# A change to a kernel

A Trainium2 kernel in Tile for eight cores. Each change is traced through the code before it is run; then its result is given, and at the end why.

## The inputs

From the reference program:

~~~python
kernel_name = 'mk_rec_standalone_d1_rec_r8_c379e7'
_drawn_inputs = setup_float32
def setup_float32(seed: int=0):
    np.random.seed(seed)
    _w = jnp.asarray
    def _rec_inputs():
        import jax
        import jax.numpy as jnp
        _rk = jax.random.key(0)
        r_x = -0.000292821 + 1.00034 * jax.random.normal(jax.random.fold_in(_rk, 1), (512, 64, 32), jnp.float32)
        return r_x
    r_x = _rec_inputs()
    def _L0_rec_setup():
        import jax, jax.numpy as jnp
        import numpy as np
        B, F, E = (256, 64, 32)
        H1, H2 = (64, 64)
        def _cin_layer(x0, hidden, W, b, n_fields, h_prev):
            Wr = W.reshape(W.shape[0], n_fields, h_prev)
            z = jnp.einsum('ofh,bef,beh->boe', Wr, x0, hidden) + b[:, None]
            return jax.nn.relu(z)
        key = jax.random.key(0)
        k_x, k_w1, k_b1, k_w2, k_b2 = jax.random.split(key, 5)
        x = jax.random.normal(k_x, (B, F, E), dtype=jnp.float32)
        lim1 = float(np.sqrt(6.0 / (F * F + 2 * H1)))
        W1 = jax.random.uniform(k_w1, (2 * H1, F * F), jnp.float32, -lim1, lim1)
        b1 = jnp.zeros((2 * H1,), jnp.float32)
        lim2 = float(np.sqrt(6.0 / (F * H1 + H2)))
        W2 = jax.random.uniform(k_w2, (H2, F * H1), jnp.float32, -lim2, lim2)
        b2 = jnp.zeros((H2,), jnp.float32)
        return {'x': x, 'W1': W1, 'b1': b1, 'W2': W2, 'b2': b2}
    _L0_rec_all = _L0_rec_setup()
    _L0_rec_in = {k: v for k, v in _L0_rec_all.items() if k in ('W1', 'b1', 'W2', 'b2')}
    del _L0_rec_all
    return {'r_x': r_x, 'L0_rec_W1': _L0_rec_in['W1'], 'L0_rec_b1': _L0_rec_in['b1'], 'L0_rec_W2': _L0_rec_in['W2'], 'L0_rec_b2': _L0_rec_in['b2']}
def setup_float32(seed=0):
    import zlib
    import numpy as np
    out = dict(_drawn_inputs(seed))
    spreads = {'L0_rec_b1': (0.0, 0.1), 'L0_rec_b2': (0.0, 0.1)}
    factors = {}
    for name, (base, spread) in spreads.items():
        noise = np.random.default_rng([zlib.crc32(name.encode()), seed]).standard_normal(out[name].shape)
        drawn = base * np.exp(spread * noise) if base else spread * noise
        out[name] = jnp.asarray(drawn.astype(out[name].dtype))
    for name, factor in factors.items():
        out[name] = (out[name] * factor).astype(out[name].dtype)
    return out
def setup_inputs():
    return {k: jnp.asarray(v).astype(jnp.bfloat16) for k, v in setup_float32(0).items()}
~~~

## The kernel

This version passes the check below.

~~~python
import contextlib
import numpy as np
import ml_dtypes
import concourse.bass as bass
from concourse import mybir
ALU = mybir.AluOpType
AF = mybir.ActivationFunctionType
BF = mybir.dt.bfloat16
F32 = mybir.dt.float32
X_AX = mybir.AxisListType.X
SQ_UV = []
P_UV = [(0, 1), (0, 2), (0, 3), (1, 2), (1, 3), (2, 3)]
SIZES = (16, 16, 16, 16)
NC_ = len(SIZES)
OFF = [sum(SIZES[:c]) for c in range(NC_)]
NP_ = 2 * len(P_UV)
NS = 2 * len(SQ_UV) + 5
L1, L2, L3, LD = NS - 5, NS - 3, NS - 2, NS - 1
NT = NP_ + NS
JMIN = min(v for _, v in P_UV)
NJ = 4 - JMIN
SQ_NAMES = [f"sq{u}{v}{k}" for u, v in SQ_UV for k in range(2)] + ["L1a", "L1b", "L2", "L34", "D"]
ORDER = """
    x0zm x0a i2 xs2 idn S_L1 w1:s cent EF EH Ex3 a0_D:v S_small Ex7 Xb_2 Vx3:v Ex0 Vx7:a xs3 Ey3 pmisc Vx0:v Ex4
    ni Vy3:a s0_L34 Xa_2 Vx4:v s0_L1a a0_L34 Y_2 s0_L1b pr0_03:v a0_L1a Ey2 Ex5 a0_L1b s0_L2 g_L1:v g_L2:p Ey1
    g_L3:v Vy2:a Tq0 gp_23:p Vy1:v Wq0:a TL2 z1_0_L1a Vx5:v WL2:a z1_0_L1b gp_12:p a0_L2 z1_0_L34 gp_03:v Ex1 Y_3
    gp_02:v z1_0_L2 Vx1:a pr0_02:p Td gp_13:v Xb_3 gp_01:v Tp2 Wd pr0_13:v Ex2 Xa_3 Tp0 z1_0_D xs1 Wp2:v Wp0:a
    Ex6 Tp4 x0_2 pr0_12:v Vx6:a pr0_01:p z1_0_p030 z1_0_p020 w2 Wp4:a pr2_12:v z1_0_p031 z1_0_p121 Vx2:a x0_3
    z1_0_p131 pr2_23:v z1_0_p130 z1_0_p021 pr0_23:v z1_2_p231 pr2_01:p z1_0_p120 pr2_02:v z1_0_p010 z1_0_p230
    pr2_03:v z1_0_p011 z1_0_p231 z1_2_p021 pr2_13:v r1_0 z1_2_p121 z1_2_p031 z1_2_p230 Eh0_3 Eh0_0 pr3_03:v
    pr3_12:p Eh0_2 Xb_1 Vh0_0:a Eh0_1 pr3_02:v z1_2_p120 Vh0_3:a Xa_1 z1_2_p030 pr3_23:v Vh0_2:a z1_2_p011 Y_1
    s2_2 a3_D:v Vh0_1:a pr3_01:p s2_0 pr3_13:v x0_1 a2_D:a z1_3_p120 Q0_3:v zb_0 a2_L2 z1_2_p010 z1_2_p131 a2_L1b
    z1_2_p130 z1_2_L2 a2_L34 Q0_0:v z1_2_p020 Q0_7:p z1_2_L1b a2_L1a z1_2_L34 z1_2_D z1_2_L1a Q0_4:v z1_3_p131
    r1_2 s3_2 z1_3_p121 a3_L34 Q0_2:v hs_2 T2 z1_3_p020 W2:a z1_3_L34 a3_L2 z1_3_p231 pr1_12:v z1_3_p030 s1_2
    pr1_23:v s1_0 pr1_03:p z1_1_p120 a1_L1b a1_D:v hl_2 z1_1_p231 Q0_6:v z1_1_p121 a1_L2 z1_1_p230 a1_L1a
    z1_1_L1b z1_1_L2 a1_L34 pr1_13:v z1_1_D z1_1_L1a bc2 pr1_01:p z1_1_p031 pr1_02:v z1_1_p131 z1_1_p130 Q0_5:v
    z1_1_L34 z1_1_p021 z1_1_p020 z1_1_p030 Q2_6:v z1_3_p010 Q2_7:p z1_1_p010 z1_1_p011 z2_0_3 r1_1 Q0_1:v z2_0_0
    hs_1 z2_0_4 Q2_4:v z2_0_1 z2_0_7 Q2_2:v z1_3_L2 z1_3_p011 z1_3_p021 hl_1 Q2_5:p s3_0 Q2_0:v z1_3_p031 a3_L1a
    z1_3_p230 z1_3_D a3_L1b z1_3_L1a Q2_1:v z2_0_2 z1_3_L1b z1_3_p130 Q2_3:v z2_0_6 r1_3 z2_0_5 hs_3 Q1_4:v zb_2
    z2_2_6 r2_0:a Q1_2:p z2_2_0 Q1_3:v z2_2_7 z2_2_3 hl_3 z2_2_2 Q1_1:v z2_2_4 z2_2_1 Q1_6:v z2_2_5 s1 Q1_0:p
    Q1_7:v r2_2:a e_2 e_0 Q1_5:v zb_1 m_2:a s1c:a z2_1_3 m_0:a s1m z2_1_7 s1k:a Q3_6:v z2_1_5 z2_1_4 Q3_1:v
    z2_1_2 bz_2 bz_0 Q3_3:p z2_1_0 Q3_7:v z2_1_6 o_0 z2_1_1 o_2 Q3_4:v zb_3 z2_3_1 r2_1:a e_1 z2_3_6 m_1:a Q3_2:v
    z2_3_4 z2_3_7 Q3_0:v z2_3_2 bz_1 bz_4 z2_3_3 Q3_5:v o_1 z2_3_0 o_4 z2_3_5 r2_3:a e_3 m_3:a bz_3 o_3
""".split()
def input_shard_spec():
    return {"r_x": (("core_a", "core_b", "hbm"), None, None)}
def _pairs():
    sq = [[(8 * a + u + 4 * k, 4 * b + v) for a in range(8) for b in range(16)] for u, v in SQ_UV for k in range(2)]
    l1 = [(4 * k + u, 32 + 4 * kk + u) for u in range(4) for k in range(8) for kk in range(8)]
    l2 = [(32 * g + 4 * k + u, 32 * g + 16 + 4 * kk + u)
          for g in range(2) for u in range(4) for k in range(4) for kk in range(4)]
    l3 = [(16 * g + 4 * k + u, 16 * g + 8 + 4 * kk + u)
          for k in range(2) for u in range(4) for g in range(4) for kk in range(2)]
    l4 = [(8 * g + u, 8 * g + u + 4) for u in range(4) for g in range(8)]
    return sq + [l1[:128], l1[128:], l2, l3 + l4]
def _tables():
    c = np.zeros((128, LD, 64), np.float32)
    for t, prs in enumerate(_pairs()):
        for p, (f, h) in enumerate(prs):
            c[p, t, f] = -1
            c[p, t, h] = -1
    e = np.zeros((128, 4, 16), np.float32)
    for p in range(128):
        for g in range(4):
            e[p, g, 4 * g + p // 32] = 1
    return np.concatenate([c.reshape(128, LD * 64), e.reshape(128, 64)], 1).astype(ml_dtypes.bfloat16)
def _ap(t, off, dims):
    base = t[:, 0:1]
    return bass.AP(base.tensor, base.offset + off, [list(base.ap[0])] + [list(d) for d in dims])
def kernel(tc, ins, outs):
    nc = tc.nc
    x, W1, b1, W2, b2 = (ins[k] for k in ("r_x", "L0_rec_W1", "L0_rec_b1", "L0_rec_W2", "L0_rec_b2"))
    out = outs[0]
    ni_tab = nc.inline_tensor(_tables(), name="ni_tab")
    W = [32 * n for n in SIZES]
    xs = {c: nc.dram_tensor(f"xs{c}", (64, W[c]), BF) for c in range(1, NC_)}
    hs = {c: nc.dram_tensor(f"hs{c}", (64, W[c]), BF) for c in range(1, NC_)}
    DV, PL, AC, PE, SP = nc.vector, nc.gpsimd, nc.scalar, nc.tensor, nc.sync
    ENG = {"a": AC, "v": DV, "p": PL, "s": SP}
    with (
        tc.sbuf_pool(name="one", bufs=1) as one,
        tc.sbuf_pool(name="p3", bufs=3) as p3,
        tc.sbuf_pool(name="qp", bufs=11) as qp,
        tc.psum_pool(name="pa", bufs=5) as pa,
        tc.psum_pool(name="pz", bufs=3) as pz,
        tc.manual_schedule(),
    ):
        x0 = one.tile([128, 2048], BF, name="x0")
        x0z = one.tile([128, W[0]], BF, name="x0z")
        w1 = one.tile([128, 4096], BF, name="w1")
        w2 = one.tile([64, 512], BF, name="w2")
        zz = one.tile([128, 512], BF, name="zz")
        junk = one.tile([128, 1], BF, name="junk")
        w2m = one.tile([128, 256], BF, name="w2m")
        X = [one.tile([128, 8, W[c]], BF, name=f"X{c}") for c in range(NC_)]
        Y = [one.tile([128, NJ, W[c]], BF, name=f"Y{c}") for c in range(NC_)]
        ni = one.tile([128, LD + 1, 64], BF, name="ni")
        bb = one.tile([128, 1], BF, name="bb")
        bias = one.tile([128, 1], F32, name="bias")
        idn = one.tile([128, 128], BF, name="idn")
        i2 = one.tile([128, 64], BF, name="i2")
        EF = one.tile([128, 8, 128], BF, name="EF")
        EH = one.tile([128, 4, 128], BF, name="EH")
        S = one.tile([128, LD, 128], BF, name="S")
        wg = one.tile([128, NT - 1, 128], BF, name="wg")
        w1t = one.tile([128, NT, 128], BF, name="w1t")
        w2t = one.tile([128, 8, 256], BF, name="w2t")
        R1 = one.tile([128, 2048], BF, name="R1")
        b2r = one.tile([1, 64], BF, name="b2r")
        ones = one.tile([1, 128], BF, name="ones")
        ROWS = SIZES + (64,)
        mine = [one.tile([n, 64], BF, name=f"mine{k}") for k, n in enumerate(ROWS)]
        every = [one.tile([n, 8, 64], BF, name=f"every{k}") for k, n in enumerate(ROWS)]
        S1 = one.tile([128, 64], BF, name="S1")
        ps, sq, pr, z1s, z2s, H, Q, R2, cnt = {}, {}, {}, {}, {}, {}, {}, {}, {}
        def bank():
            return pa.tile([128, 512], F32, name="pst", tag="pa")
        def cols(c):
            return slice(32 * OFF[c], 32 * OFF[c] + W[c])
        def evac(eng, dst, src, scale=1.0):
            if eng is AC:
                if scale == 1.0:
                    AC.copy(dst, src)
                else:
                    AC.mul(dst, src, scale)
            elif scale == 1.0:
                DV.tensor_copy(out=dst, in_=src)
            else:
                DV.tensor_scalar(out=dst, in0=src, scalar1=scale, scalar2=None, op0=ALU.mult)
        def xdma(eng, dst, c):
            eng.dma_start(out=dst.rearrange("f (b e) -> f b e", e=32),
                          in_=x[OFF[c]:OFF[c] + SIZES[c]].rearrange("b f e -> f b e"))
        def sel(dst, a, adims, b=None, bdims=None, eng=DV):
            if b is None:
                eng.tensor_copy(out=dst, in_=_ap(i2, a, adims))
            else:
                eng.tensor_tensor(out=dst, in0=_ap(i2, a, adims), in1=_ap(i2, b, bdims), op=ALU.add)
        def consts(n):
            if n == "i2":
                PL.memset(i2[:], 0.0)
                for base in (0, -64):
                    PL.affine_select(out=i2[:], in_=i2[:], compare_op=ALU.not_equal, fill=1.0, base=base,
                                     pattern=[[-1, 64]], channel_multiplier=1)
            elif n == "idn":
                PL.memset(idn[:], 0.0)
                PL.affine_select(out=idn[:], in_=idn[:], compare_op=ALU.not_equal, fill=1.0, base=0,
                                 pattern=[[-1, 128]], channel_multiplier=1)
            elif n == "S_small":
                for g in range(2):
                    sel(S[:, L2, 64 * g:64 * g + 64].rearrange("f (u a b) -> f u a b", u=4, a=4),
                        32 * g, [[1, 4], [4, 4], [0, 4]], 32 * g + 16, [[1, 4], [0, 4], [4, 4]], PL)
                for k in range(2):
                    sel(S[:, L3, 32 * k:32 * k + 32].rearrange("f (u g b) -> f u g b", u=4, g=4),
                        4 * k, [[1, 4], [16, 4], [0, 2]], 8, [[1, 4], [16, 4], [4, 2]], PL)
                sel(S[:, L3, 64:96].rearrange("f (u g) -> f u g", u=4), 0, [[1, 4], [8, 8]], 4, [[1, 4], [8, 8]], PL)
                PL.memset(S[:, L3, 96:128], 0.0)
            elif n == "x0zm":
                DV.memset(x0z[64:128, :], 0.0)
            elif n == "pmisc":
                PL.dma_start(out=bb[:, 0:1], in_=b1[:].unsqueeze(1))
                PL.memset(wg[:, G + L3, 96:128], 0.0)
                PL.memset(w1t[64:128, G + LD, :], 0.0)
                PL.dma_start(out=b2r[:], in_=b2[:].unsqueeze(0))
                PL.memset(ones[:], 1.0)
            elif n == "EH":
                sel(EH[:].rearrange("f j (a b) -> f j a b", a=8), 0, [[1, 4], [0, 8], [4, 16]])
            elif n == "EF":
                sel(EF[:].rearrange("f i (a b) -> f i a b", a=8), 0, [[1, 8], [8, 8], [0, 16]])
            elif n == "S_L1":
                sel(S[:, L1:L1 + 2, :].rearrange("f t (u a b) -> f (t u) a b", u=2, a=8),
                    0, [[1, 4], [4, 8], [0, 8]], 32, [[1, 4], [0, 8], [4, 8]])
            else:
                u, v = int(n[2]), int(n[3])
                k = SQ_UV.index((u, v))
                sel(S[:, 2 * k:2 * k + 2, :].rearrange("f t (a b) -> f t a b", a=8),
                    u, [[4, 2], [8, 8], [0, 16]], v, [[0, 2], [0, 8], [4, 16]])
        G = NP_
        def gather(n, eng):
            def add(dst, a, adims, b, bdims):
                eng.tensor_tensor(out=dst, in0=_ap(w1, a, adims), in1=_ap(w1, b, bdims), op=ALU.add)
            if n == "g_L1":
                add(wg[:, G + L1:G + L1 + 2, :].rearrange("o t (u a b) -> o (t u) a b", u=2, a=8),
                    32, [[65, 4], [256, 8], [4, 8]], 2048, [[65, 4], [4, 8], [256, 8]])
            elif n == "g_L2":
                for g in range(2):
                    add(wg[:, G + L2, 64 * g:64 * g + 64].rearrange("o (u a b) -> o u a b", u=4, a=4),
                        2080 * g + 16, [[65, 4], [256, 4], [4, 4]], 2080 * g + 1024, [[65, 4], [4, 4], [256, 4]])
            elif n == "g_L3":
                for k in range(2):
                    add(wg[:, G + L3, 32 * k:32 * k + 32].rearrange("o (u g b) -> o u g b", u=4, g=4),
                        256 * k + 8, [[65, 4], [1040, 4], [4, 2]], 512 + 4 * k, [[65, 4], [1040, 4], [256, 2]])
                add(wg[:, G + L3, 64:96].rearrange("o (u g) -> o u g", u=4),
                    4, [[65, 4], [520, 8]], 256, [[65, 4], [520, 8]])
            else:
                u, v = int(n[-2]), int(n[-1])
                k = G + 2 * SQ_UV.index((u, v)) if n.startswith("g_") else 2 * P_UV.index((u, v))
                add(wg[:, k:k + 2, :].rearrange("o t (a b) -> o t a b", a=8),
                    64 * u + v, [[256, 2], [512, 8], [4, 16]], 64 * v + u, [[4, 2], [8, 8], [256, 16]])
        def tgroup(n):
            if n == "L2":
                return G + L2, 2
            k = int(n[1:])
            if n[0] == "q":
                return G + 2 * k, min(4, L1 + 2 - 2 * k)
            return 2 * k, min(4, NP_ - 2 * k)
        def transp(n):
            ps[n] = bank()
            t0, m = tgroup(n)
            for k in range(m):
                PE.matmul(ps[n][:, 128 * k:128 * k + 128], lhsT=wg[:, t0 + k, :], rhs=idn[:], start=True, stop=True)
        def transp_evac(n, eng):
            t0, m = tgroup(n)
            evac(eng, w1t[:, t0:t0 + m, :], ps[n][:, 0:128 * m].rearrange("p (t o) -> p t o", t=m),
                 0.5 if t0 >= G else 1.0)
        def diag():
            ps["d"] = bank()
            d = ps["d"][0:64, 0:128]
            PE.matmul(d, lhsT=_ap(w1, 0, [[65, 64]]), rhs=idn[:], start=True, stop=False)
            for t in range(LD):
                PE.matmul(d, lhsT=ni[:, t, :], rhs=w1t[:, G + t, :], start=False, stop=(t == L3))
        def zbank():
            return pz.tile([128, 512], F32, name="z", tag="z")
        def z1_tile(c, n):
            if c not in z1s:
                z1s[c] = zbank()
                cnt["z1", c] = 0
            if n[0] == "p":
                t = 2 * P_UV.index((int(n[1]), int(n[2]))) + int(n[3])
                rhs = pr[c][:, t, 0:W[c]]
            else:
                t = G + SQ_NAMES.index(n)
                rhs = sq[c][:, t - G, 0:W[c]]
            k = cnt["z1", c]
            PE.matmul(z1s[c][:, 0:W[c]], lhsT=w1t[:, t, :], rhs=rhs, start=(k == 0), stop=(k == NT - 1))
            cnt["z1", c] = k + 1
        def zbank():
            return pz.tile([128, 512], F32, name="z", tag="z")
        def z2_bias(c):
            z2s[c] = zbank()
            n = W[c] // 128
            PE.matmul(z2s[c][:, 0:64 * n], lhsT=ones[:], rhs=b2r[:].unsqueeze(1).broadcast_to([1, n, 64]),
                      start=True, stop=False)
            cnt["z2", c] = 0
        def z2_tile(c, i):
            cnt["z2", c] += 1
            for t in range(4):
                for g in range(W[c] // 128):
                    PE.matmul(z2s[c][:, 64 * g:64 * g + 64], lhsT=Q[c, i][:, t, 128 * g:128 * g + 128],
                              rhs=w2t[:, i, 64 * t:64 * t + 64], start=False,
                              stop=(cnt["z2", c] == 8 and t == 3 and g == W[c] // 128 - 1))
        def expand(n):
            ps[n] = bank()
            if n[0] == "h":
                c, t = int(n[1]), int(n[3])
                PE.matmul(ps[n][:, 0:W[c]], lhsT=EH[64:128, t, :], rhs=R1[64:128, cols(c)], start=True, stop=True)
            else:
                lhs = EH if n[0] == "y" else EF
                PE.matmul(ps[n][:, 0:W[0]], lhsT=lhs[:, int(n[1]), :], rhs=x0z[:], start=True, stop=True)
        def expand_evac(n, eng):
            if n[0] == "h":
                c, t = int(n[1]), int(n[3])
                if c not in H:
                    H[c] = p3.tile([128, 4, 512], BF, name="H")
                evac(eng, H[c][:, t, 0:W[c]], ps[n][:, 0:W[c]])
            elif n[0] == "y":
                evac(eng, Y[0][:, int(n[1]) - JMIN, :], ps[n][:, 0:W[0]])
            else:
                evac(eng, X[0][:, int(n[1]), :], ps[n][:, 0:W[0]])
        def s1red():
            ps["s1"] = bank()
            rv = R1[:].rearrange("o (b e) -> o b e", e=32)
            for e in range(32):
                PE.matmul(ps["s1"][:, 0:64], lhsT=idn[:], rhs=rv[:, :, e], start=(e == 0), stop=(e == 31))
        def step(word):
            n, _, e = word.partition(":")
            eng = ENG.get(e)
            if n in ("i2", "idn", "S_small", "pmisc", "EH", "EF", "x0zm") or n.startswith("S_"):
                consts(n)
            elif n == "x0a":
                xdma(SP, x0z[0:64, :], 0)
            elif n == "w1":
                eng.dma_start(out=w1[:], in_=W1[:, :])
            elif n == "ni":
                SP.dma_start(out=ni[:].rearrange("p t f -> p (t f)"), in_=ni_tab[:, :])
            elif n.startswith("xs"):
                xdma(SP, xs[int(n[2:])][:, :], int(n[2:]))
            elif n.startswith("x0_"):
                c = int(n[3:])
                SP.dma_start(out=x0[:, cols(c)], in_=xs[c][:, :].unsqueeze(0).broadcast_to([2, 64, W[c]]))
            elif n.startswith("Y_"):
                c = int(n[2:])
                SP.dma_start(out=Y[c][:].rearrange("p j n -> p (j n)"),
                             in_=xs[c].rearrange("(h j) n -> h (j n)", j=4)[:, W[c] * JMIN:]
                             .unsqueeze(0).broadcast_to([8, 16, W[c] * NJ]))
            elif n.startswith(("Xa_", "Xb_")):
                c, k = int(n[3:]), 4 * int(n[1] == "b")
                SP.dma_start(out=X[c][:, k:k + 4, :].rearrange("p i n -> p (i n)"),
                             in_=xs[c].rearrange("(f i) n -> f (i n)", i=8)[:, W[c] * k:W[c] * (k + 4)]
                             .unsqueeze(1).broadcast_to([8, 16, 4 * W[c]]))
            elif n == "w2":
                SP.dma_start(out=w2[:].rearrange("o (f h) -> o f h", f=8),
                             in_=W2.rearrange("o (f i h) -> o f i h", i=8, h=64)[:, :, bass.ds(SP.partition_id(), 1), :]
                             .rearrange("o f i h -> o f (i h)"))
            elif n.startswith(("Ex", "Ey", "Eh")):
                expand(n[1:])
            elif n.startswith(("Vx", "Vy", "Vh")):
                expand_evac(n[1:], eng)
            elif n.startswith("g"):
                gather(n, eng)
            elif n == "Td":
                diag()
            elif n == "Wd":
                AC.copy(w1t[0:64, G + LD, :], ps["d"][0:64, 0:128])
                AC.copy(bias[:], bb[:])
            elif n == "T2":
                ps[n] = bank()
                for k in range(4):
                    PE.matmul(ps[n][:, 64 * k:64 * k + 64], lhsT=_ap(w2, k, [[4, 128]]), rhs=i2[0:64, :],
                              start=True, stop=True)
            elif n == "W2":
                evac(eng, w2m[:], ps["T2"][:, 0:256])
            elif n == "bc2":
                cc.remote_dma_broadcast_einops(w2t[:], w2m[:], remote_sem=cc.sems[NC_ + 1], repeat="R p f -> S p R f")
                cc.wait_inc(cc.sems[NC_ + 1], 16, acquire=[w2t[:]])
            elif n.startswith("T"):
                transp(n[1:])
            elif n.startswith("W"):
                transp_evac(n[1:], eng)
            elif n.startswith("z1_"):
                z1_tile(int(n[3]), n[5:])
            elif n.startswith("z2_"):
                z2_tile(int(n[3]), int(n[5]))
            elif n.startswith("pr"):
                c, u, v = int(n[2]), int(n[4]), int(n[5])
                if c not in pr:
                    pr[c] = p3.tile([128, NP_, 512], BF, name="pr")
                k = 2 * P_UV.index((u, v))
                eng.tensor_tensor(out=pr[c][:, k:k + 2, 0:W[c]], in0=X[c][:, u:u + 5:4, :],
                                  in1=Y[c][:, v - JMIN:v - JMIN + 1, :].broadcast_to([128, 2, W[c]]), op=ALU.mult)
            elif n.startswith("Q"):
                c, i = int(n[1]), int(n[3])
                Q[c, i] = qp.tile([128, 4, 512], BF, name="Q")
                eng.tensor_tensor(out=Q[c, i][:, :, 0:W[c]],
                                  in0=X[c][:, i, :].unsqueeze(1).broadcast_to([128, 4, W[c]]),
                                  in1=H[c][:, :, 0:W[c]], op=ALU.mult)
            elif n.startswith("r1_"):
                c = int(n[3:])
                AC.activation(out=R1[:, cols(c)], in_=z1s[c][:, 0:W[c]], func=AF.Relu, bias=bias[:])
            elif n.startswith("hs_"):
                c = int(n[3:])
                SP.dma_start(out=hs[c][:, :], in_=R1[64:128, cols(c)])
            elif n.startswith("hl_"):
                c = int(n[3:])
                H[c] = p3.tile([128, 4, 512], BF, name="H")
                SP.dma_start(out=H[c][:, :, 0:W[c]],
                             in_=hs[c].rearrange("(h t) n -> h t n", t=4).unsqueeze(0).broadcast_to([8, 16, 4, W[c]]))
            elif n.startswith("r2_"):
                c = int(n[3:])
                R2[c] = p3.tile([128, 256], BF, name="R2")
                h = W[c] // 2
                if eng is AC:
                    AC.activation(out=R2[c][:, 0:h], in_=z2s[c][:, 0:h], func=AF.Relu)
                else:
                    DV.tensor_scalar(out=R2[c][:, 0:h], in0=z2s[c][:, 0:h], scalar1=0.0, scalar2=None, op0=ALU.max)
            elif n.startswith("zb_"):
                z2_bias(int(n[3:]))
            elif n.startswith("e_"):
                c = int(n[2:])
                ps[n] = bank()
                m = W[c] // 128
                for g in range(m):
                    PE.matmul(ps[n][0:SIZES[c], 0:64], lhsT=ni[:, LD, 16 * g:16 * g + SIZES[c]],
                              rhs=R2[c][:, 64 * g:64 * g + 64], start=(g == 0), stop=(g == m - 1))
            elif n.startswith("m_"):
                c = int(n[2:])
                evac(eng, mine[c][:], ps[f"e_{c}"][0:SIZES[c], 0:64])
            elif n.startswith("bz_"):
                k = int(n[3:])
                cc.remote_dma_broadcast_einops(every[k][:], mine[k][:], remote_sem=cc.sems[k], repeat="R p f -> S p R f")
                cc.wait_inc(cc.sems[k], 16, acquire=[every[k][:]])
            elif n.startswith("o_"):
                k = int(n[2:])
                if k == NC_:
                    SP.dma_start(out=ov[:, :, 0:64], in_=every[k][:])
                else:
                    SP.dma_start(out=ov[OFF[k]:OFF[k] + SIZES[k], :, 64:128], in_=every[k][:])
            elif n == "s1":
                s1red()
            elif n == "s1c":
                evac(eng, S1[:], ps["s1"][:, 0:64])
            elif n == "s1m":
                ps[n] = bank()
                PE.matmul(ps[n][0:64, 0:64], lhsT=S1[:], rhs=idn[:, 0:64], start=True, stop=True)
            elif n == "s1k":
                evac(eng, mine[NC_][:], ps["s1m"][0:64, 0:64])
            elif n.startswith("s0_"):
                t = SQ_NAMES.index(n[3:])
                ps["a", 0, n[3:]] = p = bank()
                PE.matmul(p[:, 0:W[0]], lhsT=S[:, t, :], rhs=x0z[:], start=True, stop=True)
            elif n[0] == "s" and n[1].isdigit():
                c, k = int(n[1]), int(n[3:])
                for t in range(k, min(k + 2, LD)):
                    hf = t % 2
                    ps["a", c, SQ_NAMES[t]] = p = bank()
                    PE.matmul(p[:, 0:W[c]], lhsT=S[64 * hf:64 * hf + 64, t, :],
                              rhs=x0[64 * hf:64 * hf + 64, cols(c)], start=True, stop=True)
            elif n[0] == "a" and n[1].isdigit():
                c, m = int(n[1]), n[3:]
                if c not in sq:
                    sq[c] = p3.tile([128, NS, 512], BF, name="sq")
                dst = sq[c][:, SQ_NAMES.index(m), 0:W[c]]
                if m == "D":
                    src = x0z[:] if c == 0 else x0[:, cols(c)]
                    if eng is AC:
                        AC.activation(out=dst, in_=src, func=AF.Square)
                    else:
                        eng.tensor_tensor(out=dst, in0=src, in1=src, op=ALU.mult)
                    return
                AC.activation(out=dst, in_=ps["a", c, m][:, 0:W[c]], func=AF.Square)
            else:
                raise ValueError(word)
        cc = None
        ov = out.rearrange("(r p) f -> p r f", r=8)
        DV.memset(zz[:], 0.0)
        AC.activation(out=junk[:], in_=zz[:, 0:1], func=AF.Square)
        warm = zbank()
        for _ in range(6):
            PE.matmul(warm[:], lhsT=zz[:, 0:128], rhs=zz[:], start=True, stop=True)
        step("i2")
        step("idn")
        with contextlib.ExitStack() as stack:
            for word in ORDER:
                if word == "cent":
                    cc = stack.enter_context(
                        tc.collective(replica_groups=[list(range(8))], shared_outs=[w2t[:]] + [e[:] for e in every],
                                      sems=NC_ + 2))
                elif word not in ("i2", "idn"):
                    step(word)
~~~

## The check

Each version is built for the chip and then run in the instruction-level simulator with its race detector on. The run must end, and the outputs must be finite and agree with the reference within bounds. A version can fail by a data race, a semaphore race, a deadlock, NaN or inf, wrong values, a read of memory that it has not written, or a refusal by the build. The simulator fills memory that was never written with NaN and refuses most reads of bytes that still belong to an earlier tile. Tile gives a tile its slot at its first write; tiles of one tag take their slots in the order in which the code first writes them, while other ready work may be reordered; a deadlock over slots is found when the kernel is built.

## Change 1, to the kernel above

~~~diff
--- before.py
+++ after.py
@@ -10,6 +10,7 @@
 X_AX = mybir.AxisListType.X
 SQ_UV = []
 P_UV = [(0, 1), (0, 2), (0, 3), (1, 2), (1, 3), (2, 3)]
+PE_SYM = ('p0', 'p2', 'p4')
 SIZES = (16, 16, 16, 16)
 NC_ = len(SIZES)
 OFF = [sum(SIZES[:c]) for c in range(NC_)]
@@ -21,26 +22,26 @@
 NJ = 4 - JMIN
 SQ_NAMES = [f"sq{u}{v}{k}" for u, v in SQ_UV for k in range(2)] + ["L1a", "L1b", "L2", "L34", "D"]
 ORDER = """
-    x0zm x0a i2 xs2 idn S_L1 w1:s cent EF EH Ex3 a0_D:v S_small Ex7 Xb_2 Vx3:v Ex0 Vx7:a xs3 Ey3 pmisc Vx0:v Ex4
-    ni Vy3:a s0_L34 Xa_2 Vx4:v s0_L1a a0_L34 Y_2 s0_L1b pr0_03:v a0_L1a Ey2 Ex5 a0_L1b s0_L2 g_L1:v g_L2:p Ey1
-    g_L3:v Vy2:a Tq0 gp_23:p Vy1:v Wq0:a TL2 z1_0_L1a Vx5:v WL2:a z1_0_L1b gp_12:p a0_L2 z1_0_L34 gp_03:v Ex1 Y_3
-    gp_02:v z1_0_L2 Vx1:a pr0_02:p Td gp_13:v Xb_3 gp_01:v Tp2 Wd pr0_13:v Ex2 Xa_3 Tp0 z1_0_D xs1 Wp2:v Wp0:a
-    Ex6 Tp4 x0_2 pr0_12:v Vx6:a pr0_01:p z1_0_p030 z1_0_p020 w2 Wp4:a pr2_12:v z1_0_p031 z1_0_p121 Vx2:a x0_3
-    z1_0_p131 pr2_23:v z1_0_p130 z1_0_p021 pr0_23:v z1_2_p231 pr2_01:p z1_0_p120 pr2_02:v z1_0_p010 z1_0_p230
-    pr2_03:v z1_0_p011 z1_0_p231 z1_2_p021 pr2_13:v r1_0 z1_2_p121 z1_2_p031 z1_2_p230 Eh0_3 Eh0_0 pr3_03:v
-    pr3_12:p Eh0_2 Xb_1 Vh0_0:a Eh0_1 pr3_02:v z1_2_p120 Vh0_3:a Xa_1 z1_2_p030 pr3_23:v Vh0_2:a z1_2_p011 Y_1
-    s2_2 a3_D:v Vh0_1:a pr3_01:p s2_0 pr3_13:v x0_1 a2_D:a z1_3_p120 Q0_3:v zb_0 a2_L2 z1_2_p010 z1_2_p131 a2_L1b
-    z1_2_p130 z1_2_L2 a2_L34 Q0_0:v z1_2_p020 Q0_7:p z1_2_L1b a2_L1a z1_2_L34 z1_2_D z1_2_L1a Q0_4:v z1_3_p131
-    r1_2 s3_2 z1_3_p121 a3_L34 Q0_2:v hs_2 T2 z1_3_p020 W2:a z1_3_L34 a3_L2 z1_3_p231 pr1_12:v z1_3_p030 s1_2
-    pr1_23:v s1_0 pr1_03:p z1_1_p120 a1_L1b a1_D:v hl_2 z1_1_p231 Q0_6:v z1_1_p121 a1_L2 z1_1_p230 a1_L1a
-    z1_1_L1b z1_1_L2 a1_L34 pr1_13:v z1_1_D z1_1_L1a bc2 pr1_01:p z1_1_p031 pr1_02:v z1_1_p131 z1_1_p130 Q0_5:v
-    z1_1_L34 z1_1_p021 z1_1_p020 z1_1_p030 Q2_6:v z1_3_p010 Q2_7:p z1_1_p010 z1_1_p011 z2_0_3 r1_1 Q0_1:v z2_0_0
-    hs_1 z2_0_4 Q2_4:v z2_0_1 z2_0_7 Q2_2:v z1_3_L2 z1_3_p011 z1_3_p021 hl_1 Q2_5:p s3_0 Q2_0:v z1_3_p031 a3_L1a
-    z1_3_p230 z1_3_D a3_L1b z1_3_L1a Q2_1:v z2_0_2 z1_3_L1b z1_3_p130 Q2_3:v z2_0_6 r1_3 z2_0_5 hs_3 Q1_4:v zb_2
-    z2_2_6 r2_0:a Q1_2:p z2_2_0 Q1_3:v z2_2_7 z2_2_3 hl_3 z2_2_2 Q1_1:v z2_2_4 z2_2_1 Q1_6:v z2_2_5 s1 Q1_0:p
-    Q1_7:v r2_2:a e_2 e_0 Q1_5:v zb_1 m_2:a s1c:a z2_1_3 m_0:a s1m z2_1_7 s1k:a Q3_6:v z2_1_5 z2_1_4 Q3_1:v
-    z2_1_2 bz_2 bz_0 Q3_3:p z2_1_0 Q3_7:v z2_1_6 o_0 z2_1_1 o_2 Q3_4:v zb_3 z2_3_1 r2_1:a e_1 z2_3_6 m_1:a Q3_2:v
-    z2_3_4 z2_3_7 Q3_0:v z2_3_2 bz_1 bz_4 z2_3_3 Q3_5:v o_1 z2_3_0 o_4 z2_3_5 r2_3:a e_3 m_3:a bz_3 o_3
+    x0zm x0a i2 xs2 pmisc EH w1:s S_L1 xs1 EF Ex0 a0_D:a idn Ey1 Y_2 Vx0:a S_small Ex4 Vy1:v Xa_2 Ey2 Vx4:a Ex6
+    Xb_2 cent Vy2:v s0_L2 ni Vx6:a pr0_01:v Ex1 a0_L2 s0_L1b pr0_02:p Vx1:v s0_L1a a0_L1b Ex5 Tp0 g_L1:v a0_L1a
+    Tp4 Xa_1 Wp0:v Vx5:a Tp2 Xb_1 Wp4:a Ex2 pr0_12:v g_L2:p z1_0_p010 Y_1 Vx2:a z1_0_p020 Wp2:v g_L3:p z1_0_p021
+    Ex7 xs3 Ey3 Vx7:v z1_0_p011 x0_1 z1_0_p120 z1_0_p121 Vy3:v w2 Tq0 s0_L34 Wq0:a Ex3 pr0_13:v x0_2 pr0_23:p
+    a0_L34 TL2 z1_0_L1a WL2:v Vx3:a z1_0_L1b z1_0_p131 pr0_03:v z1_0_L34 Td pr2_03:v z1_0_L2 pr2_01:v pr2_23:p Wd
+    z1_0_p031 z1_0_D pr2_13:v z1_0_p030 z1_2_p010 z1_0_p130 pr2_12:v z1_0_p230 z1_0_p231 pr2_02:v z1_2_p121 r1_0
+    z1_2_p231 z1_2_p120 z1_2_p020 Eh0_0 Eh0_1 pr1_12:v pr1_01:p Vh0_0:a Eh0_3 Y_3 Eh0_2 pr1_02:v Vh0_3:a s1_0
+    Xb_3 z1_2_p230 Vh0_2:a pr1_03:v z1_2_p031 Xa_3 Vh0_1:a z1_2_p030 pr1_23:v z1_1_p030 a1_L1a x0_3 z1_1_p011
+    Q0_7:p Q0_2:v s2_2 a1_L1b s2_0 a2_L2 z1_2_p011 Q0_0:v z1_2_p131 a2_L34 z1_2_p021 a2_L1a z1_2_L2 z1_2_L34
+    a2_D:a z1_2_p130 Q0_5:v z1_2_L1a a2_L1b z1_1_p120 z1_2_D a1_D:a z1_2_L1b Q0_4:v z1_1_p021 r1_2 z1_1_p031
+    pr1_13:p z1_1_p010 z1_1_p231 hs_2 Q0_1:v z1_1_L1a z1_1_p121 s3_0 s3_2 pr3_01:v a3_L1b T2 pr3_02:p z1_1_L1b
+    a3_L34 a3_D:v z1_3_p011 Q0_3:v z1_1_p130 a3_L2 hl_2 z1_3_L34 a3_L1a z1_1_p131 z1_1_D W2:a pr3_23:v z1_1_p230
+    s1_2 bc2 pr3_03:p Q0_6:v z1_3_L1a a1_L2 z1_3_p230 z1_3_p231 a1_L34 z1_1_L2 pr3_13:v zb_0 z1_1_L34 z1_1_p020
+    pr3_12:v z1_3_D r1_1 z1_3_p030 Q2_3:p Q2_0:v z1_3_p031 z1_3_p120 hs_1 z1_3_p121 z2_0_7 Q2_5:v z2_0_5 z2_0_0
+    Q2_1:v z2_0_2 hl_1 z2_0_4 Q2_6:v z2_0_1 Q2_2:p z2_0_3 Q2_7:v z1_3_p021 z1_3_p020 z1_3_p131 z1_3_p130 z1_3_L2
+    Q2_4:v z1_3_L1b z1_3_p010 z2_0_6 r1_3 Q1_0:v zb_2 z2_2_3 r2_0:a hs_3 z2_2_1 Q1_4:v Q1_1:p z2_2_6 z2_2_0
+    Q1_7:v z2_2_4 hl_3 z2_2_7 Q1_2:v z2_2_5 s1 Q1_6:v z2_2_2 s1c:a Q1_3:p s1m e_0 Q1_5:v r2_2:a zb_1 z2_1_4 m_0:a
+    s1k:a e_2 z2_1_7 Q3_0:v m_2:a z2_1_5 zb_3 z2_1_0 Q3_3:v z2_3_0 z2_1_2 Q3_1:v bz_2 z2_1_1 bz_4 bz_0 Q3_2:p
+    z2_1_3 Q3_5:v z2_1_6 o_0 z2_3_1 o_4 r2_1:a Q3_6:v z2_3_5 o_2 e_1 z2_3_3 Q3_4:v m_1:a z2_3_6 Q3_7:v bz_1
+    z2_3_4 z2_3_2 o_1 z2_3_7 r2_3:a e_3 m_3:v bz_3 o_3
 """.split()
 def input_shard_spec():
     return {"r_x": (("core_a", "core_b", "hbm"), None, None)}
@@ -207,7 +208,22 @@
             ps[n] = bank()
             t0, m = tgroup(n)
             for k in range(m):
-                PE.matmul(ps[n][:, 128 * k:128 * k + 128], lhsT=wg[:, t0 + k, :], rhs=idn[:], start=True, stop=True)
+                dst = ps[n][:, 128 * k:128 * k + 128]
+                if n not in PE_SYM:
+                    PE.matmul(dst, lhsT=wg[:, t0 + k, :], rhs=idn[:], start=True, stop=True)
+                    continue
+                t = t0 + k
+                if t < NP_:
+                    (u, v), z = P_UV[t // 2], t % 2
+                    two = ((64 * u + v + 256 * z, [[512, 8], [4, 16]]), (64 * v + u + 4 * z, [[8, 8], [256, 16]]))
+                elif t < G + L1:
+                    (u, v), z = SQ_UV[(t - G) // 2], t % 2
+                    two = ((64 * u + v + 256 * z, [[512, 8], [4, 16]]), (64 * v + u + 4 * z, [[8, 8], [256, 16]]))
+                else:
+                    o = 130 * (t - G - L1)
+                    two = ((32 + o, [[65, 2], [256, 8], [4, 8]]), (2048 + o, [[65, 2], [4, 8], [256, 8]]))
+                for q, (off, dims) in enumerate(two):
+                    PE.matmul(dst, lhsT=_ap(w1, off, dims), rhs=idn[:], start=(q == 0), stop=(q == 1))
         def transp_evac(n, eng):
             t0, m = tgroup(n)
             evac(eng, w1t[:, t0:t0 + m, :], ps[n][:, 0:128 * m].rearrange("p (t o) -> p t o", t=m),
~~~

### Trace

1. The diff, hunk by hunk.
   - Hunk 1 adds `PE_SYM = ('p0', 'p2', 'p4')`, a module constant.
   - Hunk 2 replaces `ORDER`. It drops the six `gp_*` words, moves others, and moves some evacuations between engines. It touches the first-write order of tags `pa` (5), `z` (3), `Q` (11), and `sq`, `pr` (3 each).
   - Hunk 3 changes `transp`. For names in `PE_SYM` it reads `w1` through two strided patterns and accumulates two matmuls into each 128-column slice of a `pa` bank, instead of one matmul from `wg`.

2. Names in `PE_SYM`. `transp(n[1:])` receives `p0`, `p4`, `p2`, `q0`, `L2`. `tgroup` gives p0 tiles 0–3, p2 tiles 4–7, p4 tiles 8–11, so all 12 pair tiles take the new path. `q0` and `L2` still read `wg`: `q0` is G+0, G+1 (min(4, L1+2) = 2, since L1 = 0), written by `g_L1`. `L2` covers G+L2 and G+L3, written by `g_L2`, `g_L3` and the memset in `pmisc`. All three gathers remain before their transposes, and no reader of `wg[:, 0:12]` is left.

3. Are the patterns equal to the removed gather? That added `64u+v` with [[256,2],[512,8],[4,16]] and `64v+u` with [[4,2],[8,8],[256,16]]. Fixing the first dim at z gives `64u+v+256z` with [[512,8],[4,16]] and `64v+u+4z` with [[8,8],[256,16]], exactly the new text.
   - t=0: (0,1), z=0, offsets 1 and 64.
   - t=7: (1,2), z=1, offsets 64+2+256=322 and 128+1+4=133.
   - t=11: (2,3), z=1, offsets 387 and 198. The largest element of the first is 387+3584+60=4031, of the second 198+56+3840=4094, both below 4096.
   The result matches, with rounding to bf16 once fewer.

4. Accumulation in the bank. Slice k runs start=True, then start=False with stop. The Trainium skill's PSUM page says that the first matmul clears bits over the whole bank and quadrants but not data. Slice k is complete before slice k+1 starts, so the clear costs nothing, and the second matmul adds where its partner has just set bits. The groups never interleave.

5. Is the operand legal? lhsT is bf16 on 128 partitions, with dim 0 taken from `w1` unchanged and free size 8×16 = 128; rhs is `idn` 128×128; the output is fp32 [128,128]. Steps 4, 8, 256, 512 fit the 16-bit field. Single-dim strided stationary operands already occur in `diag`; a two-dim free pattern is the new form. The skill's SBUF page describes an operand as up to 4-D step/count pairs, so nothing printed refuses it. `w1:s` comes before `Tp0`, and `w1` is never rewritten.

6. Slots of `pa`, in first-write order: x0, y1, x4, y2, x6, sL2, x1, sL1b, sL1a, x5, p0, p4, p2, x2, x7, y3, q0, sL34, x3, L2, d. Does each find the tile five before it read out? sL2 is paired with Vx0, x1 with Vy1, sL1b with Vx4, sL1a Vy2, x5 Vx6, p0 a0_L2, p4 Vx1, p2 a0_L1b, x2 a0_L1a, x7 Vx5, y3 Wp0, q0 Wp4, sL34 Wp2, x3 Vx2, L2 Vx7, d Vy3. Every one stands earlier in the order.
   - Next h0, h1, h3, h2 are paired with Wq0, a0_L34, Vx3, WL2. `s1_0` is paired with Wd, Vh0_0; `s2_2` with Vh0_1, Vh0_3; `s2_0` Vh0_2, a1_L1a; `s3_0` a1_L1b, a2_L2; `s3_2` a2_L34, a2_L1a; T2 a2_L1b; `s1_2` a3_L1a, a3_L1b; s1 a3_L2; s1m a3_L34; e_0 W2; e_2 a1_L2; e_1 a1_L34; e_3 s1c. All precede.

7. Slots of `z`: warm, z1_0, z1_2, z1_1, z1_3, z2_0, z2_2, z2_1, z2_3. z1_1 needs only the warm matmuls; z1_3 needs r1_0, z2_0 needs r1_2, z2_2 needs r1_1, z2_1 needs r1_3, z2_3 needs r2_0. Each is earlier. So the suspected cycle does not arise.

8. Slots of `Q`. Writes: Q0 in order 7,2,0,5,4,1,3,6, then Q2 3,0,5, making 11. Eleven back, Q2_1 (12th) is paired with z2_0_7, standing before it; Q2_6 with z2_0_2; Q2_2 z2_0_0; Q2_7 z2_0_5; Q2_4 z2_0_4; Q1_0 z2_0_1; Q1_4 z2_0_3; Q1_1 z2_0_6; Q1_7 z2_2_3; Q1_2 z2_2_0; Q1_6 z2_2_5; Q1_3 z2_2_1; Q1_5 z2_2_6. Then Q3_0 is paired with z2_2_2, Q3_3 z2_2_7, Q3_1 z2_2_4, Q3_2 z2_1_0, Q3_5 z2_1_4, Q3_6 z2_1_1, Q3_4 z2_1_7, Q3_7 z2_1_2. All hold.

9. Fourth tiles in the three-slot tags. `pr3` and `sq3` follow all z1_0 reads; `H[3]` at `hl_3` follows all Q0 products; `R2[3]` follows e_0.

10. Does each chunk have its full set, so that start and stop fall right? z1_0 counts 010,020,021,011,120,121,L1a,L1b,131,L34,L2,031,D,030,130,230,231 = 17 = NT, then `r1_0`. z1_2 ends with L1b at 17 before `r1_2`; z1_1 ends with 020 at 17 before `r1_1`; z1_3 ends with 010 at 17 before `r1_3`. Each z2 chunk has 8 before its `r2`.

11. Producers before readers. pr0_01 uses x0, x4, y1; pr0_12 x1, x5, y2; pr0_23 x2, x6, y3; Q0_7 x7; Q0_3 x3: all evacuated earlier. z1_0_p120 follows Wp2, z1_0_p131 follows Wp4, z1_0_D follows Wd. `Td` follows `ni`, Wq0 and WL2. `xs1`, `xs2`, `xs3` precede their X, Y and x0 loads. `bias` is written in Wd before `r1_0`. `bc2` follows W2 and `cent`, and precedes the first z2; each `bz_k` follows its `m` or `s1k`.

12. Moved engines, among others: a0_D to ScalarE as Square, Vx1/Vx7/Vy2/Vy3 evacuations and m_3 on VectorE reading PSUM, products on GpSimd touching SBUF only. No `:p` word touches PSUM. Tile orders the accesses across engines, same-bank pairs included.

13. Weighing: the riskiest new access is the two-dim stationary read of `w1` accumulated with its mirror. It closes on the matching offsets of step 3 and on `start=(q == 0), stop=(q == 1)`. What remains is a possible builder objection to that operand form, which no printed line supports. The forecast is a pass.

Verdict before the run: it passes the check (chance of passing: 90 in 100).

### Result

The version was refused by the build.

~~~text
AssertionError: matmul: the stationary operand (lhsT) lowers to [[4096, 128], [512, 8], [4, 16]], which must be a [K, M] pattern with exactly one free dimension (got 3 dims including the partition dim); slice or rearrange lhsT so its free dims merge (the compiler back end: "RHS AP can only have one free dimension")
~~~

## Trying a fix

The message says that `lhsT` lowers to [[4096, 128], [512, 8], [4, 16]] and may have only one free dimension. [4096, 128] is the partition dimension of `w1`; [512, 8] and [4, 16] are the first entry of `two`. They cannot merge: 16 steps of 4 span 64, not 512. The mirror's [8, 8], [256, 16] cannot either. The line set off is `PE.matmul(dst, lhsT=_ap(w1, off, dims), ...)`; step 5 let it pass. `diag` and `T2` keep one free dimension. A repair can form the sum through the moving operand, as `z2_bias` streams two free dimensions, then use a contiguous stationary operand. Summing with `lhsT=idn`, copying to `wg` and transposing into the same bank supplies both. Restoring the six gathers would discard the TensorE sum; a separate bank would shift `pa`.

~~~diff
--- before.py
+++ after.py
@@ -224,5 +224,10 @@
                     two = ((32 + o, [[65, 2], [256, 8], [4, 8]]), (2048 + o, [[65, 2], [4, 8], [256, 8]]))
                 for q, (off, dims) in enumerate(two):
-                    PE.matmul(dst, lhsT=_ap(w1, off, dims), rhs=idn[:], start=(q == 0), stop=(q == 1))
+                    PE.matmul(dst, lhsT=idn[:], rhs=_ap(w1, off, dims), start=(q == 0), stop=(q == 1))
+            if n in PE_SYM:
+                evac(DV, wg[:, t0:t0 + m, :], ps[n][:, 0:128 * m].rearrange("p (t o) -> p t o", t=m))
+                for k in range(m):
+                    PE.matmul(ps[n][:, 128 * k:128 * k + 128], lhsT=wg[:, t0 + k, :], rhs=idn[:],
+                              start=True, stop=True)
         def transp_evac(n, eng):
             t0, m = tgroup(n)
~~~

Each stationary operand is now `idn` or a contiguous 128-column tile of `wg`, one free dimension each. The sum is rounded to bf16 in `wg`, as the gather did, and the transpose preserves it. Reusing `ps[n]` adds no slot; Tile orders the VectorE read between the two rounds of TensorE writes, all dependencies pointing backward. The remaining risks are the moving pattern's shape against `dst`, for which `z2_bias` is a precedent, and a fault in the new `ORDER` hidden so far. Chance of passing: 88 in 100.

The patched version passed the check.

The run confirms that the build takes these operands and that outputs and order hold in the simulator; the patched version was not run on a chip. The patch cures the fault for the check: no stationary operand keeps two free dims, and TensorE still forms the sum. It gives up the direct path from `w1`: it adds three VectorE copies through `wg` and a TensorE wait on each. "Each stationary operand is now" fits `transp` alone: the others stay as they were, among them the strided ones of `diag` and `T2`.

## Why change 1 failed

Without `perf_mode=DoubleRow`, as here, a matmul's stationary operand must be a `[K, M]` pattern with one free dim, or with free dims that merge: outer step equal to inner step times inner count. The rule comes from the build's own message. Before the change, each transpose read `lhsT=wg[:, t0 + k, :]`, a flat tile that the gathers had already filled from the strided views.

On a chip. The build refuses this version, so no program exists and nothing reaches a chip.

The trace in hindsight. Step 5 went wrong. It noticed that "a two-dim free pattern is the new form" and closed on "nothing printed refuses it", from the SBUF page's general operand of up to four dims. It assumed that this general form holds for lhsT, although it had itself seen that the strided operand of `diag` has a single free dim, and it did not compare the other stationary operands. The printed calls pointed the other way: `_ap(w1, 0, [[65, 64]])`, `_ap(w2, k, [[4, 128]])`, `wg[:, t0 + k, :]`, `EH[64:128, t, :]` and `ones[:]` all have one free dim, while `z2_bias` passes its broadcast of `b2r`, with two, as the moving operand. The patched version keeps that division: the same patterns pass the build once they are moving operands.

Step 13 repeated the error by ranking the operand as the riskiest access and then closing it on offsets and `start`/`stop` flags, which concern values, not legality. The offset arithmetic of step 3 holds but does not bear on the refusal. Its "rounding to bf16 once fewer" is wrong as a gain in the values: the gather rounds the sum once, and transposing that bf16 value and storing it in `w1t` with scale 1.0 changes nothing, while the direct path would round the same sum once on its way into `w1t`.

To carry over. When a change feeds a matmul's lhsT straight from a strided view instead of a gathered tile, check that its free dims merge into one: outer step equal to inner step times inner count.
